# A change to a kernel

A Trainium2 kernel in Tile for eight cores. Each change is traced through the code before it is run; then its result is given, and at the end why.

## The inputs

From the reference program:

~~~python
kernel_name = 'mk_early_fusion_d1_tok_img1024_r4_79979d'
~~~

The reference program's inputs, by name, type and shape, before any split over the cores:

~~~text
x: bfloat16 [16, 3, 96, 96]
txt: bfloat16 [16, 77, 256]
L0_tok_W: bfloat16 [768, 256]
L0_tok_b: bfloat16 [256]
L0_tok_cls_token: bfloat16 [1, 1, 256]
L0_tok_pos_embedding: bfloat16 [1, 37, 256]
L0_tok_gamma: bfloat16 [256]
L0_tok_beta: bfloat16 [256]
L0_attn_W_dq: bfloat16 [128, 256]
L0_attn_W_uq: bfloat16 [256, 128]
L0_attn_W_dkv: bfloat16 [128, 256]
L0_attn_W_uk: bfloat16 [256, 128]
L0_attn_W_uv: bfloat16 [256, 128]
L0_attn_W_o: bfloat16 [256, 256]
L0_ffn_w_gate: bfloat16 [1024, 256]
L0_ffn_w_up: bfloat16 [1024, 256]
L0_ffn_w_down: bfloat16 [256, 1024]
~~~

## The kernel

This version passes the check below.

~~~python
from contextlib import ExitStack
import ml_dtypes
import numpy as np
import concourse.bass as bass
import concourse.tile as tile
from concourse import mybir
F32 = mybir.dt.float32
BF = mybir.dt.bfloat16
HF = mybir.dt.float16
ALU = mybir.AluOpType
ACT = mybir.ActivationFunctionType
AX = mybir.AxisListType
T = 114
E = 256
NH = 16
MAGIC = 1536.0
GROUPS = [list(range(8))]
CORE8 = ("core_a", "core_b", "hbm")
def input_shard_spec():
    return {
        "x": (CORE8, None, None, None),
        "txt": (CORE8, None, None),
        "L0_ffn_w_gate": (CORE8, None),
        "L0_ffn_w_up": (CORE8, None),
        "L0_ffn_w_down": (None, CORE8),
    }
NC_ = 128 + 5 * T
def _positions():
    p0 = np.arange(T)
    p1 = p0.copy()
    p1[:64] = np.arange(64) + 37
    p1[64:101] = np.arange(37)
    return p0, p1
def _consts():
    c = np.zeros((128, NC_), np.float32)
    c[:, :128] = np.eye(128)
    for b, pos in enumerate(_positions()):
        ok = pos[None, :] <= pos[:, None]
        m = np.where(ok, 0.0, -1e30)
        o = 128 + T + 2 * T * b
        c[:T, o : o + T] = m
        c[:T, o + T : o + 2 * T] = m.T
    o = 128
    for i in range(36):
        for r in (1 + i, 65 + i):
            c[i + 1, o + r] = 1
            c[37, o + r] = 1
    for r in (0, 64):
        c[0, o + r] = 1
        c[38, o + r] = 1
    return c.astype(ml_dtypes.bfloat16)
def kernel(tc, ins, outs):
    nc = tc.nc
    out = outs[0]
    W = ins["L0_tok_W"]
    cst_dram = nc.inline_tensor(_consts(), name="cst")
    ET = mybir.EngineType
    with (
        ExitStack() as stack,
        tc.sbuf_pool(name="sb", bufs=1) as sb,
        tc.psum_pool(name="pa", bufs=1) as pa,
    ):
        S = [pa.tile([128, 512], F32, name="S%d" % i) for i in range(4)]
        Q = [pa.tile([128, 512], F32, name="Q%d" % i) for i in range(2)]
        G = [pa.tile([128, 512], F32, name="G%d" % i) for i in range(2)]
        def st_(shape, dt, name):
            return sb.tile(shape, dt, name=name)
        def mm(out, lhsT, rhs, start=True, stop=True):
            nc.tensor.matmul(out, lhsT, rhs, start=start, stop=stop, skip_group_check=True)
        manual = stack.enter_context(ExitStack())
        manual.enter_context(tc.manual_schedule(engines={ET.PE, ET.Activation, ET.DVE, ET.Pool}))
        warm = st_([128, 512], BF, "warm")
        nc.vector.memset(warm[:], 0.0)
        xr = st_([72, 768], BF, "xr")
        nc.sync.dma_start(out=xr[:], in_=ins["x"].rearrange("b c (r p) w -> (b c r) (p w)", p=8))
        cst = st_([128, NC_], BF, "cst")
        nc.scalar.dma_start(out=cst[:, 0 : 128 + T], in_=cst_dram[:, 0 : 128 + T])
        wt = st_([128, 6, E], BF, "wt")
        Wv = W.rearrange("(n q) e -> q n e", q=128)
        nc.sync.dma_start(out=wt[:, 0:3, :], in_=Wv[:, 0:3, :])
        nc.sync.dma_start(out=wt[:, 3:6, :], in_=Wv[:, 3:6, :])
        pbc = st_([39, E], BF, "pbc")
        nc.scalar.dma_start(out=pbc[0:37, :], in_=ins["L0_tok_pos_embedding"][0, :, :])
        nc.gpsimd.dma_start(out=pbc[37:38, :], in_=ins["L0_tok_b"][:].unsqueeze(0))
        nc.gpsimd.dma_start(out=pbc[38:39, :], in_=ins["L0_tok_cls_token"][0, :, :])
        gam = st_([T, E], BF, "gam")
        nc.gpsimd.dma_start(out=gam[:], in_=ins["L0_tok_gamma"][:].partition_broadcast(T))
        tx = st_([T, 2, E], BF, "tx")
        beta = ins["L0_tok_beta"][:]
        txt = ins["txt"]
        fw = st_([128, 3, E], BF, "fw")
        nc.gpsimd.dma_start(out=tx[0:37, 0, :], in_=beta.partition_broadcast(37))
        nc.gpsimd.dma_start(out=fw[:, 0, :], in_=ins["L0_ffn_w_gate"][:, :])
        nc.gpsimd.dma_start(out=tx[64:101, 1, :], in_=beta.partition_broadcast(37))
        nc.gpsimd.dma_start(out=fw[:, 1, :], in_=ins["L0_ffn_w_up"][:, :])
        nc.gpsimd.dma_start(
            out=fw[:, 2, :].rearrange("p (a i) -> p a i", a=2),
            in_=ins["L0_ffn_w_down"].rearrange("(a p) i -> p a i", p=128),
        )
        wuq = st_([128, 2, 128], BF, "wuq")
        nc.sync.dma_start(out=wuq[:], in_=ins["L0_attn_W_uq"].rearrange("(a p) l -> p a l", p=128))
        wdq = st_([128, E], BF, "wdq")
        nc.sync.dma_start(out=wdq[:], in_=ins["L0_attn_W_dq"][:, :])
        nc.scalar.dma_start(out=tx[37:T, 0, :], in_=txt[0, :, :])
        nc.scalar.dma_start(out=tx[0:64, 1, :], in_=txt[1, 0:64, :])
        nc.sync.dma_start(out=tx[101:T, 1, :], in_=txt[1, 64:77, :])
        wuk = st_([128, 2, 128], BF, "wuk")
        nc.sync.dma_start(out=wuk[:], in_=ins["L0_attn_W_uk"].rearrange("(a p) l -> p a l", p=128))
        wdkv = st_([128, E], BF, "wdkv")
        nc.sync.dma_start(out=wdkv[:], in_=ins["L0_attn_W_dkv"][:, :])
        wo = st_([128, 2, E], BF, "wo")
        nc.sync.dma_start(out=wo[:], in_=ins["L0_attn_W_o"].rearrange("(a p) j -> p a j", p=128))
        nc.sync.dma_start(out=cst[:, 128 + T :], in_=cst_dram[:, 128 + T :])
        wuv = st_([128, 2, 128], BF, "wuv")
        nc.gpsimd.dma_start(out=wuv[:], in_=ins["L0_attn_W_uv"].rearrange("(a p) l -> p a l", p=128))
        nc.scalar.preload_act_table_set("natural_log_exp_and_others")
        ident = cst[:, 0:128]
        sel = cst[0:39, 128 : 128 + T]
        o = 128 + T
        maskq = [cst[0:T, o + 2 * T * b : o + 2 * T * b + T] for b in range(2)]
        maskt = [cst[0:T, o + 2 * T * b + T : o + 2 * T * b + 2 * T] for b in range(2)]
        eps = st_([128, 1], F32, "eps")
        nc.vector.memset(eps[:], 1e-5)
        neghalf = st_([128, 1], F32, "neghalf")
        nc.vector.memset(neghalf[:], -0.5)
        onesf = st_([128, 128], F32, "onesf")
        nc.vector.memset(onesf[:], 1.0)
        mq = st_([128, 2, NH, 32], HF, "mq")
        mk = st_([128, 2, NH, 32], HF, "mk")
        xT = st_([128, 12, 37], BF, "xT")
        nc.vector.memset(xT[:, :, 0:1], 0.0)
        nc.vector.memset(mq[:], 0.0)
        nc.vector.memset(mk[:], 0.0)
        negm = [st_([T, NH, 32], BF, "negm%d" % b) for b in range(2)]
        va = [st_([T, NH, 17], HF, "va%d" % b) for b in range(2)]
        for b in range(2):
            nc.vector.memset(negm[b][:], 0.0)
            nc.vector.memset(va[b][:, :, 16:17], 1.0)
        tall = st_([128, 8, 3], F32, "tall")
        wall = [st_([128, 8, E], BF, "wall%d" % t) for t in range(3)]
        oall = [st_([T, 8, n], BF, "oall%d" % i) for i, n in enumerate((E, E))]
        cc = stack.enter_context(
            tc.collective(replica_groups=GROUPS, shared_outs=[t[:] for t in (tall, *wall, *oall)], sems=6)
        )
        fill = Q[0]
        def fillers(n, cols=512):
            for _ in range(n):
                mm(fill[:, 0:cols], warm[:, 0:128], warm[:, 0:cols])
        fillers(5)
        xr2 = st_([72, 6, 8, 16], BF, "xr2")
        nc.vector.tensor_copy(out=xr2[:], in_=xr[:].rearrange("q (p v s) -> q v p s", p=8, v=6))
        for v in range(6):
            mm(
                S[v // 3][:, 72 * (v % 3) : 72 * (v % 3) + 72], xr2[:, v].rearrange("q p s -> q (p s)"),
                ident[0:72, 0:72].rearrange("p (r h) -> p h r", h=2),
            )
        fillers(1)
        for k in range(2):
            nc.vector.tensor_copy(
                out=xT[:, :, 1:].rearrange("p q (r v) -> p q r v", v=6)[:, :, :, 3 * k : 3 * k + 3],
                in_=S[k][:, 0:216].rearrange("p (v q r) -> p q r v", v=3, r=6),
            )
        mm(S[2][0:T, 0:E], sel, pbc[:], True, False)
        for n in range(6):
            c, hf = n // 2, n % 2
            for b in range(2):
                mm(
                    S[2][64 * b : 64 * b + 37, 0:E], xT[:, 6 * hf + 3 * b + c, :],
                    wt[:, n, :], False, n == 5,
                )
        bsel = st_([T, 2], F32, "bsel")
        for b in range(2):
            nc.vector.tensor_reduce(
                out=bsel[:, b : b + 1], in_=ident[0:T, 64 * b : 64 * b + 37], axis=AX.X, op=ALU.add
            )
        nc.vector.tensor_scalar(
            out=bsel[:], in0=bsel[:], scalar1=1e4, scalar2=1e4, op0=ALU.mult, op1=ALU.subtract
        )
        kone = st_([128, 1], F32, "kone")
        nc.vector.tensor_reduce(
            out=kone[:], in_=ident.rearrange("p (i r) -> p i r", r=32)[:, :, 16:17], axis=AX.XY, op=ALU.add
        )
        identh = st_([128, 128], HF, "identh")
        nc.vector.tensor_copy(out=identh[:], in_=ident)
        part = st_([128, 3], F32, "part")
        def absum(i):
            nc.vector.tensor_reduce(
                out=part[:, i : i + 1], in_=fw[:, i, :], axis=AX.X, op=ALU.add, apply_absolute_value=True
            )
        absum(0)
        wuqT = st_([128, E], BF, "wuqT")
        pu_ = G[0]
        for a in range(2):
            mm(pu_[:, 128 * a : 128 * a + 128], wuq[:, a, :], ident)
        nc.scalar.copy(out=wuqT[:], in_=pu_[:, 0:E])
        fillers(1)
        pB = G[1]
        mqT = st_([128, 2, E], HF, "mqT")
        for jb in range(2):
            mm(pB[:, 256 * jb : 256 * jb + 256], wuqT[:, 128 * jb : 128 * jb + 128], wdq[:])
        pA = G[0]
        for cb in range(2):
            mm(pA[:, 256 * cb : 256 * cb + 256], wdq[:, 128 * cb : 128 * cb + 128], wuqT[:])
        wT = st_([128, 3, E], BF, "wT")
        pfw = Q[1]
        def fw_t(i):
            for a in range(2):
                mm(
                    pfw[:, 256 * (i % 2) + 128 * a : 256 * (i % 2) + 128 * a + 128],
                    fw[:, i, 128 * a : 128 * a + 128], ident,
                )
        fillers(1)
        fw_t(0)
        fw_t(1)
        fillers(1)
        h = st_([T, 2, E], F32, "h")
        st0 = st_([T, 6], F32, "st0")
        nc.vector.bn_stats(out=st0[:], in_=S[2][0:T, 0:E])
        mv0 = st_([T, 2], F32, "mv0")
        nc.vector.bn_aggr(out=mv0[:], in_=st0[:])
        t0 = st_([T, E], F32, "t0")
        nc.vector.scalar_tensor_tensor(
            out=t0[:], in0=S[2][0:T, 0:E], scalar=mv0[:, 0:1], in1=gam[:], op0=ALU.subtract, op1=ALU.mult
        )
        rb = st_([T, 2], F32, "rb")
        ln0 = st_([T, 1], F32, "ln0")
        nc.scalar.activation(out=ln0[:], in_=mv0[:, 1:2], func=ACT.Ln, bias=eps[0:T, :])
        def rstd0(b):
            nc.scalar.activation(
                out=rb[:, b : b + 1], in_=ln0[:], func=ACT.Exp, scale=-0.5, bias=bsel[:, b : b + 1]
            )
        rstd0(0)
        nc.scalar.copy(out=mqT[:].rearrange("p k e -> p (k e)"), in_=pB[:])
        rstd0(1)
        x1 = [st_([T, E], HF, "x1%d" % b) for b in range(2)]
        m1 = [st_([T, 2], F32, "m1%d" % b) for b in range(2)]
        s1 = [st_([T, 6], F32, "s1%d" % b) for b in range(2)]
        r1, ln1 = [None, None], [None, None]
        x1T = [st_([128, 2, T], HF, "x1T%d" % b) for b in range(2)]
        def blend(b):
            nc.vector.scalar_tensor_tensor(
                out=h[:, b, :], in0=t0[:], scalar=rb[:, b : b + 1], in1=tx[:, b, :], op0=ALU.mult, op1=ALU.add
            )
        def stats(b):
            nc.vector.bn_stats(out=s1[b][:], in_=h[:, b, :])
            nc.vector.bn_aggr(out=m1[b][:], in_=s1[b][:])
        def rstd1(b):
            ln1[b] = st_([T, 1], F32, "ln1%d" % b)
            r1[b] = st_([T, 1], F32, "r1%d" % b)
            nc.scalar.activation(out=ln1[b][:], in_=m1[b][:, 1:2], func=ACT.Ln, bias=eps[0:T, :])
        def rstd1_exp(b):
            nc.scalar.activation(out=r1[b][:], in_=ln1[b][:], func=ACT.Exp, scale=-0.5)
        def normed(b):
            nc.vector.tensor_scalar(
                out=x1[b][:], in0=h[:, b, :], scalar1=m1[b][:, 0:1], scalar2=r1[b][:], op0=ALU.subtract, op1=ALU.mult
            )
        def x1t(b):
            px = (S[0], G[1])[b]
            for a in range(2):
                mm(px[:, a * T : a * T + T], x1[b][:, 128 * a : 128 * a + 128], identh[0:T, 0:T])
            return px
        def x1_evac(b, px):
            eng = (nc.vector.tensor_copy, nc.scalar.copy)[b]
            eng(out=x1T[b][:].rearrange("p a t -> p (a t)"), in_=px[:, 0 : 2 * T])
        woT = st_([128, 2, E], BF, "woT")
        keffT = st_([128, E], HF, "keffT")
        for kc in range(2):
            for a in range(2):
                mm(
                    S[0][:, 256 * kc + 128 * a : 256 * kc + 128 * a + 128],
                    wo[:, a, 128 * kc : 128 * kc + 128], ident,
                )
        for jb in range(2):
            mm(S[3][:, 0:E], wuk[:, jb, :], mqT[:, jb, :], jb == 0, jb == 1)
        nc.scalar.copy(out=woT[:].rearrange("p k e -> p (k e)"), in_=S[0][:])
        blend(0)
        stats(0)
        rstd1(0)
        rstd1_exp(0)
        nc.scalar.copy(out=keffT[:], in_=S[3][:, 0:E])
        nc.scalar.mul(out=mq[:, :, :, 0:16], in_=pA[:].rearrange("p (k h d) -> p k h d", k=2, d=16), mul=0.25)
        absum(1)
        absum(2)
        def mask(i, m):
            mask_bank(S[i], m)
        def mask_bank(bank, m):
            mm(bank[0:T, 0 : 4 * T], ident[0:T, 0:T], m.unsqueeze(1).to_broadcast([T, 4, T]), True, False)
        mask(1, maskq[0])
        veff = st_([128, E], HF, "veff")
        mv = st_([128, 2, E], HF, "mv")
        for jb in range(2):
            mm(Q[0][:, 0:E], wuv[:, jb, :], woT[:, jb, :], jb == 0, jb == 1)
        normed(0)
        px0 = x1t(0)
        nc.scalar.copy(out=veff[:], in_=Q[0][:, 0:E])
        pD = G[1]
        for cb in range(2):
            mm(pD[:, 256 * cb : 256 * cb + 256], wdkv[:, 128 * cb : 128 * cb + 128], keffT[:])
        mm(S[3][:, 0:3], onesf[:], part[:])
        tot = st_([128, 3], F32, "tot")
        nc.scalar.copy(out=tot[:], in_=S[3][:, 0:3])
        inc = cc.remote_dma_broadcast_einops(tall[:], tot[:], remote_sem=cc.sems[0], repeat="R p f -> S p R f")
        cc.wait_inc(cc.sems[0], inc, acquire=[tall[:]])
        nc.scalar.copy(out=mk[:, :, :, 0:16], in_=pD[:].rearrange("p (k h d) -> p k h d", k=2, d=16))
        for cb in range(2):
            mm(S[2][:, 256 * cb : 256 * cb + 256], wdkv[:, 128 * cb : 128 * cb + 128], veff[:])
        blend(1)
        x1_evac(0, px0)
        qT = [st_([128, 4 * T], HF, "qT%d" % b) for b in range(2)]
        q2 = [st_([128, 4 * T], HF, "q2%d" % b) for b in range(2)]
        kT = [st_([128, 4 * T], HF, "kT%d" % b) for b in range(2)]
        pq, pk = Q, G
        def project(b, m, p):
            for c in range(4):
                for kc in range(2):
                    mm(
                        p[:, c * T : c * T + T], m[:, kc, 4 * c : 4 * c + 4, :].rearrange("p h d -> p (h d)"),
                        x1T[b][:, kc, :], c == 0 and kc == 0, kc == 1,
                    )
        def q_evac(b):
            nc.scalar.copy(out=qT[b][:], in_=pq[b][:, 0 : 4 * T])
        def k_evac(b):
            o, i = kT[b][:], pk[b][:, 0 : 4 * T]
            if b == 0:
                nc.vector.tensor_scalar(out=o, in0=i, scalar1=kone[:], scalar2=None, op0=ALU.add)
            else:
                nc.scalar.activation(out=o, in_=i, func=ACT.Identity, bias=kone[:])
        def vv(b):
            for kc in range(2):
                mm(G[0][0:T, 0:E], x1T[b][:, kc, :], mv[:, kc, :], kc == 0, kc == 1)
        def va_evac(b):
            nc.scalar.copy(
                out=va[b][:, :, 0:16], in_=G[0][0:T, 0:E].rearrange("p (h d) -> p h d", d=16)
            )
        def scores(banks, lhs, rhs):
            for c in range(4):
                ct = slice(c * T, c * T + T)
                for i, bank in banks:
                    r = slice(32 * i, 32 * i + 32)
                    mm(bank[0:T, ct], lhs[r, ct], rhs[r, ct], False, c == 3)
        def row_max(b, i):
            nc.vector.tensor_reduce(
                out=negm[b][:].rearrange("p (c i) r -> p c i r", i=4)[:, :, i, 16],
                in_=S[i][0:T, 0 : 4 * T].rearrange("p (c k) -> p c k", c=4),
                axis=AX.X, op=ALU.max, negate=True,
            )
        def sub_max(b):
            for c in range(4):
                mm(
                    pq[b][:, c * T : c * T + T], negm[b][:, 4 * c : 4 * c + 4, :].rearrange("p h r -> p (h r)"),
                    ident[0:T, 0:T], False, True,
                )
            (nc.scalar.copy, nc.vector.tensor_copy)[b](out=q2[b][:], in_=pq[b][:, 0 : 4 * T])
        ex = [st_([T, 4, 4 * T], BF, "ex%d" % b) for b in range(2)]
        py = G
        def expo(b, i, bank):
            nc.scalar.activation(out=ex[b][:, i, :], in_=bank[0:T, 0 : 4 * T], func=ACT.Exp)
        def pvmm(b, ii):
            for i in ii:
                for c in range(4):
                    hh = 4 * c + i
                    mm(py[b][0:T, 17 * hh : 17 * hh + 17], ex[b][:, i, c * T : c * T + T], va[b][:, hh, :])
        project(0, mq, pq[0])
        project(0, mk, pk[0])
        stats(1)
        rstd1(1)
        nc.vector.tensor_copy(out=wT[:, 0:2, :], in_=pfw[:].rearrange("p (i e) -> p i e", i=2))
        k_evac(0)
        nc.scalar.copy(out=mv[:].rearrange("p k e -> p (k e)"), in_=S[2][:])
        q_evac(0)
        rstd1_exp(1)
        mask(3, maskq[0])
        mask(0, maskq[0])
        mask(2, maskq[0])
        for a in range(2):
            mm(Q[1][:, 128 * a : 128 * a + 128], fw[:, 2, 128 * a : 128 * a + 128], ident)
        nc.scalar.copy(out=wT[:, 2, :], in_=Q[1][:, 0:E])
        wmean = st_([128, 3], F32, "wmean")
        nc.vector.tensor_reduce(out=wmean[:], in_=tall[:].rearrange("p r f -> p f r"), axis=AX.X, op=ALU.add)
        normed(1)
        nc.vector.tensor_scalar(
            out=wmean[:], in0=wmean[:], scalar1=1.0 / (1024 * 256), scalar2=1e-5, op0=ALU.mult, op1=ALU.max
        )
        scores([(i, S[i]) for i in range(4)], qT[0], kT[0])
        px1 = x1t(1)
        x1_evac(1, px1)
        vv(0)
        va_evac(0)
        row_max(0, 0)
        thr = st_([128, 2, 3], F32, "thr")
        for k in range(2):
            nc.vector.tensor_scalar(
                out=thr[:, k, :], in0=wmean[:], scalar1=0.5 - k, scalar2=None, op0=ALU.mult
            )
        for i in range(1, 4):
            row_max(0, i)
        sgn = st_([128, 2, 3, E], BF, "sgn")
        tern = [st_([128, E], BF, "tern%d" % t) for t in range(3)]
        def ternary(eng, i):
            for k in range(2):
                eng.tensor_scalar(
                    out=sgn[:, k, i, :], in0=wT[:, i, :], scalar1=thr[:, k, i : i + 1], scalar2=None,
                    op0=(ALU.is_gt, ALU.is_lt)[k],
                )
            eng.tensor_tensor(out=tern[i][:], in0=sgn[:, 0, i, :], in1=sgn[:, 1, i, :], op=ALU.subtract)
        def share(i):
            inc = cc.remote_dma_broadcast_einops(
                wall[i][:], tern[i][:], remote_sem=cc.sems[1 + i], repeat="R p f -> S p R f"
            )
            cc.wait_inc(cc.sems[1 + i], inc, acquire=[wall[i][:]])
        for i in range(3):
            ternary(nc.gpsimd, i)
            share(i)
        project(1, mq, pq[1])
        q_evac(1)
        project(1, mk, pk[1])
        k_evac(1)
        vv(1)
        va_evac(1)
        for i in (0, 1, 2):
            mask(i, maskq[1])
        scores([(i, S[i]) for i in (0, 1)], qT[1], kT[1])
        row_max(1, 0)
        row_max(1, 1)
        sub_max(0)
        mask(3, maskq[1])
        scores([(i, S[i]) for i in (2, 3)], qT[1], kT[1])
        row_max(1, 2)
        row_max(1, 3)
        mask_bank(S[0], maskt[0])
        mask_bank(Q[0], maskt[0])
        scores([(0, S[0]), (1, Q[0])], kT[0], q2[0])
        expo(0, 0, S[0])
        expo(0, 1, Q[0])
        mask_bank(S[1], maskt[0])
        mask_bank(S[2], maskt[0])
        scores([(2, S[1]), (3, S[2])], kT[0], q2[0])
        expo(0, 2, S[1])
        expo(0, 3, S[2])
        sub_max(1)
        pvmm(0, (0, 1))
        mask_bank(S[3], maskt[1])
        mask_bank(S[0], maskt[1])
        scores([(0, S[3]), (1, S[0])], kT[1], q2[1])
        expo(1, 0, S[3])
        expo(1, 1, S[0])
        mask_bank(Q[0], maskt[1])
        mask_bank(S[1], maskt[1])
        scores([(2, Q[0]), (3, S[1])], kT[1], q2[1])
        expo(1, 2, Q[0])
        expo(1, 3, S[1])
        pvmm(0, (2, 3))
        nc.scalar.preload_act_table(ACT.Silu)
        pvmm(1, range(4))
        h1 = [st_([T, E], F32, "h1%d" % b) for b in range(2)]
        obuf = st_([T, 2, E], BF, "obuf")
        xqT = [st_([128, 2, T], BF, "xqT%d" % b) for b in range(2)]
        sg = [st_([T, 3], F32, "sg%d" % b) for b in range(2)]
        sl = [st_([T, 2, 512], F32, "sl%d" % b) for b in range(2)]
        z = [st_([T, 2, 512], F32, "z%d" % b) for b in range(2)]
        zq = [st_([T, 2, 512], HF, "zq%d" % b) for b in range(2)]
        zT = [st_([128, 8, T], BF, "zT%d" % b) for b in range(2)]
        def small(n, name):
            return st_([T, n], F32, name)
        xqs = [None, None]
        pyv, rs, s2, m2, r2, d, am, qs, qr, sx, ama, rc, qz, sz, sd, pzs = ([None, None] for _ in range(16))
        def alloc(b):
            n = "%d" % b
            pyv[b] = py[b][0:T, 0 : 17 * NH].rearrange("p (h d) -> p h d", d=17)
            rs[b] = small(NH, "rs" + n)
            s2[b], m2[b] = small(6, "s2" + n), small(2, "m2" + n)
            for one, w, nm in (
                (r2, 1, "r2"), (am, 1, "am"), (qs, 1, "qs"), (qr, 1, "qr"), (sx, 1, "sx"), (ama, 2, "ama"),
                (rc, 2, "rc"), (qz, 1, "qz"), (sz, 1, "sz"), (sd, 1, "sd"), (d, E, "d"),
            ):
                one[b] = small(w, nm + n)
            xqs[b] = st_([T, E], HF, "xq" + n)
        def head_sum(b):
            nc.vector.reciprocal(out=rs[b][:], in_=pyv[b][:, :, 16])
        def head_norm(b):
            nc.vector.tensor_tensor(
                out=h1[b][:].rearrange("p (h d) -> p h d", d=16), in0=pyv[b][:, :, 0:16],
                in1=rs[b][:].unsqueeze(2).to_broadcast([T, NH, 16]), op=ALU.mult,
            )
        def resid2(b):
            nc.vector.tensor_add(out=h1[b][:], in0=h1[b][:], in1=h[:, b, :])
        def stats2(b):
            nc.vector.bn_stats(out=s2[b][:], in_=h1[b][:])
        def aggr2(b):
            nc.vector.bn_aggr(out=m2[b][:], in_=s2[b][:])
            nc.gpsimd.tensor_scalar(
                out=r2[b][:], in0=m2[b][:, 1:2], scalar1=1e-5, scalar2=1e-10, op0=ALU.add, op1=ALU.mult
            )
            nc.gpsimd.tensor_tensor(out=r2[b][:], in0=r2[b][:], in1=neghalf[0:T], op=ALU.pow)
        def center2(b):
            nc.vector.tensor_scalar(
                out=d[b][:], in0=h1[b][:], scalar1=m2[b][:, 0:1], scalar2=None, op0=ALU.subtract
            )
        def amax2(b):
            nc.vector.tensor_reduce(out=am[b][:], in_=d[b][:], axis=AX.X, op=ALU.max, apply_absolute_value=True)
        def quant2(b):
            nc.vector.reciprocal(out=qs[b][:], in_=am[b][:])
            nc.vector.tensor_scalar(
                out=qr[b][:], in0=qs[b][:], scalar1=r2[b][:], scalar2=127.0, op0=ALU.min, op1=ALU.mult
            )
            nc.vector.tensor_scalar(
                out=xqs[b][:], in0=d[b][:], scalar1=qr[b][:], scalar2=MAGIC, op0=ALU.mult, op1=ALU.add
            )
            nc.gpsimd.tensor_scalar(
                out=sx[b][:], in0=am[b][:], scalar1=r2[b][:], scalar2=1.0, op0=ALU.mult, op1=ALU.max
            )
            nc.gpsimd.tensor_scalar(
                out=sg[b][:], in0=wmean[0:T, :], scalar1=sx[b][:], scalar2=1e-5 / 127.0, op0=ALU.mult, op1=ALU.mult
            )
        pxq = [None, None]
        def xq_t(b):
            pxq[b] = G[b]
            for a in range(2):
                mm(pxq[b][:, a * T : a * T + T], xqs[b][:, 128 * a : 128 * a + 128], identh[0:T, 0:T])
        def xq_evac(b):
            nc.scalar.activation(
                out=xqT[b][:].rearrange("p a t -> p (a t)"), in_=pxq[b][:, 0 : 2 * T], func=ACT.Copy, bias=-MAGIC
            )
        def gate_up(b, hf):
            for t in range(2):
                for kc in range(2):
                    mm(
                        S[2 * hf + t][0:T, :], xqT[b][:, kc, :],
                        wall[t][:, 4 * hf : 4 * hf + 4, 128 * kc : 128 * kc + 128], kc == 0, kc == 1,
                    )
            nc.scalar.activation(
                out=sl[b][:, hf, :], in_=S[2 * hf][0:T, :], func=ACT.Silu, scale=sg[b][:, 0:1]
            )
        def zmul(b, hf):
            nc.vector.scalar_tensor_tensor(
                out=z[b][:, hf, :], in0=S[2 * hf + 1][0:T, :], scalar=sg[b][:, 1:2], in1=sl[b][:, hf, :],
                op0=ALU.mult, op1=ALU.mult,
            )
        def zmax(b, hf):
            nc.vector.tensor_reduce(
                out=ama[b][:, hf : hf + 1], in_=z[b][:, hf, :], axis=AX.X, op=ALU.max, apply_absolute_value=True
            )
        def zrec(b, hf):
            nc.vector.reciprocal(out=rc[b][:, hf : hf + 1], in_=ama[b][:, hf : hf + 1])
        def zclip(b):
            nc.vector.tensor_scalar(out=rc[b][:, 0:1], in0=rc[b][:, 0:1], scalar1=1e5, scalar2=None, op0=ALU.min)
        def zscale(b):
            nc.vector.tensor_scalar(
                out=qz[b][:], in0=rc[b][:, 1:2], scalar1=rc[b][:, 0:1], scalar2=127.0, op0=ALU.min, op1=ALU.mult
            )
            nc.gpsimd.tensor_scalar(
                out=sz[b][:], in0=ama[b][:, 1:2], scalar1=ama[b][:, 0:1], scalar2=1e-5, op0=ALU.max, op1=ALU.max
            )
            nc.gpsimd.tensor_scalar(
                out=sd[b][:], in0=sz[b][:], scalar1=wmean[0:T, 2:3], scalar2=1.0 / 127.0, op0=ALU.mult, op1=ALU.mult
            )
        def zquant(b):
            zv, zo = (t[b][:].rearrange("p h f -> p (h f)") for t in (z, zq))
            nc.vector.tensor_scalar(
                out=zo[:, 0:640], in0=zv[:, 0:640], scalar1=qz[b][:], scalar2=MAGIC, op0=ALU.mult, op1=ALU.add
            )
            nc.scalar.activation(
                out=zo[:, 640:1024], in_=zv[:, 640:1024], func=ACT.Copy, scale=qz[b][:], bias=MAGIC
            )
        def zq_t(b):
            pzs[b] = Q
            for hf in range(2):
                for a in range(4):
                    mm(pzs[b][hf][:, a * T : a * T + T], zq[b][:, hf, 128 * a : 128 * a + 128], identh[0:T, 0:T])
        def z_evac(b, hf):
            o = zT[b][:, 4 * hf : 4 * hf + 4, :].rearrange("p a t -> p (a t)")
            i = pzs[b][hf][:, 0 : 4 * T]
            if b == 1 and hf == 1:
                nc.vector.tensor_scalar(out=o, in0=i, scalar1=-MAGIC, scalar2=None, op0=ALU.add)
            else:
                nc.scalar.activation(out=o, in_=i, func=ACT.Copy, bias=-MAGIC)
        pd = [None, None]
        def down(b, cols=slice(0, E)):
            pd[b] = G[b if cols.start == 0 else 0]
            n = cols.stop - cols.start
            for a in range(8):
                mm(pd[b][0:T, 0:n], zT[b][:, a, :], wall[2][:, a, cols], a == 0, a == 7)
        def result(b, cols):
            nc.vector.scalar_tensor_tensor(
                out=obuf[:, b, cols], in0=pd[b][0:T, 0 : cols.stop - cols.start], scalar=sd[b][:],
                in1=h1[b][:, cols], op0=ALU.mult, op1=ALU.add,
            )
        def send(b, sem, cols):
            return cc.remote_dma_broadcast_einops(
                oall[b][:, :, cols], obuf[:, b, cols], remote_sem=sem, repeat="R p f -> S p R f"
            )
        def store(b):
            oo = out.rearrange("(r b) t e -> b t r e", b=2)[b]
            if b == 0:
                nc.sync.dma_start(out=oo, in_=oall[b][:])
            else:
                nc.sync.dma_start(out=oo[37:101], in_=oall[b][0:64])
                nc.scalar.dma_start(out=oo[0:37], in_=oall[b][64:101])
                nc.sync.dma_start(out=oo[101:T], in_=oall[b][101:T])
        def fillers2(n, bank):
            for _ in range(n):
                mm(bank[:], warm[:, 0:128], warm[:])
        alloc(0)
        alloc(1)
        head_sum(0)
        head_norm(0)
        resid2(0)
        stats2(0)
        head_sum(1)
        aggr2(0)
        center2(0)
        head_norm(1)
        amax2(0)
        resid2(1)
        quant2(0)
        fillers2(6, Q[1])
        xq_t(0)
        fillers2(2, Q[1])
        stats2(1)
        xq_evac(0)
        gate_up(0, 0)
        gate_up(0, 1)
        aggr2(1)
        center2(1)
        amax2(1)
        quant2(1)
        xq_t(1)
        xq_evac(1)
        zmul(0, 0)
        gate_up(1, 0)
        zmul(0, 1)
        gate_up(1, 1)
        zmax(0, 0)
        zrec(0, 0)
        zmax(0, 1)
        zclip(0)
        zrec(0, 1)
        zmul(1, 0)
        zscale(0)
        zquant(0)
        zmul(1, 1)
        fillers2(2, G[1])
        zq_t(0)
        z_evac(0, 0)
        z_evac(0, 1)
        zmax(1, 0)
        zrec(1, 0)
        zmax(1, 1)
        zclip(1)
        zrec(1, 1)
        down(0)
        zscale(1)
        zquant(1)
        result(0, slice(0, E))
        inc = send(0, cc.sems[4], slice(0, E))
        cc.wait_inc(cc.sems[4], inc, acquire=[oall[0][:]])
        store(0)
        zq_t(1)
        z_evac(1, 0)
        z_evac(1, 1)
        halves = [slice(0, 128), slice(128, 256)]
        inc = 0
        for cols in halves:
            down(1, cols)
            result(1, cols)
            inc += send(1, cc.sems[5], cols)
        cc.wait_inc(cc.sems[5], inc, acquire=[oall[1][:]])
        store(1)
~~~

## The check

Each version is built for the chip and then run in the instruction-level simulator with its race detector on. The run must end, and the outputs must be finite and agree with the reference within bounds. A version can fail by a data race, a semaphore race, a deadlock, NaN or inf, wrong values, a read of memory that it has not written, or a refusal by the build. The simulator fills memory that was never written with NaN and refuses most reads of bytes that still belong to an earlier tile. Tile gives a tile its slot at its first write; tiles of one tag take their slots in the order in which the code first writes them, while other ready work may be reordered; a deadlock over slots is found when the kernel is built.

## Change 1, to the kernel above

~~~diff
--- before.py
+++ after.py
@@ -365,25 +365,30 @@
         stats(1)
         rstd1(1)
         nc.vector.tensor_copy(out=wT[:, 0:2, :], in_=pfw[:].rearrange("p (i e) -> p i e", i=2))
-        k_evac(0)
+        rstd1_exp(1)
         nc.scalar.copy(out=mv[:].rearrange("p k e -> p (k e)"), in_=S[2][:])
         q_evac(0)
-        rstd1_exp(1)
+        normed(1)
         mask(3, maskq[0])
+        px1 = x1t(1)
+        x1_evac(1, px1)
+        k_evac(0)
         mask(0, maskq[0])
         mask(2, maskq[0])
-        for a in range(2):
-            mm(Q[1][:, 128 * a : 128 * a + 128], fw[:, 2, 128 * a : 128 * a + 128], ident)
-        nc.scalar.copy(out=wT[:, 2, :], in_=Q[1][:, 0:E])
         wmean = st_([128, 3], F32, "wmean")
         nc.vector.tensor_reduce(out=wmean[:], in_=tall[:].rearrange("p r f -> p f r"), axis=AX.X, op=ALU.add)
-        normed(1)
         nc.vector.tensor_scalar(
             out=wmean[:], in0=wmean[:], scalar1=1.0 / (1024 * 256), scalar2=1e-5, op0=ALU.mult, op1=ALU.max
         )
         scores([(i, S[i]) for i in range(4)], qT[0], kT[0])
-        px1 = x1t(1)
-        x1_evac(1, px1)
+        project(1, mq, pq[1])
+        for a in range(2):
+            mm(G[0][:, 128 * a : 128 * a + 128], fw[:, 2, 128 * a : 128 * a + 128], ident)
+        nc.scalar.copy(out=wT[:, 2, :], in_=G[0][:, 0:E])
+        q_evac(1)
+        project(1, mk, pk[1])
+        k_evac(1)
+        mask(0, maskq[1])
         vv(0)
         va_evac(0)
         row_max(0, 0)
@@ -411,14 +416,10 @@
         for i in range(3):
             ternary(nc.gpsimd, i)
             share(i)
-        project(1, mq, pq[1])
-        q_evac(1)
-        project(1, mk, pk[1])
-        k_evac(1)
+        mask(1, maskq[1])
         vv(1)
         va_evac(1)
-        for i in (0, 1, 2):
-            mask(i, maskq[1])
+        mask(2, maskq[1])
         scores([(i, S[i]) for i in (0, 1)], qT[1], kT[1])
         row_max(1, 0)
         row_max(1, 1)
@@ -434,11 +435,10 @@
         expo(0, 1, Q[0])
         mask_bank(S[1], maskt[0])
         mask_bank(S[2], maskt[0])
+        sub_max(1)
         scores([(2, S[1]), (3, S[2])], kT[0], q2[0])
         expo(0, 2, S[1])
         expo(0, 3, S[2])
-        sub_max(1)
-        pvmm(0, (0, 1))
         mask_bank(S[3], maskt[1])
         mask_bank(S[0], maskt[1])
         scores([(0, S[3]), (1, S[0])], kT[1], q2[1])
@@ -449,7 +449,7 @@
         scores([(2, Q[0]), (3, S[1])], kT[1], q2[1])
         expo(1, 2, Q[0])
         expo(1, 3, S[1])
-        pvmm(0, (2, 3))
+        pvmm(0, range(4))
         nc.scalar.preload_act_table(ACT.Silu)
         pvmm(1, range(4))
         h1 = [st_([T, E], F32, "h1%d" % b) for b in range(2)]
~~~

### Trace

1. Hunks, in order.
 - (a) `rstd1_exp(1)`, `normed(1)`, `x1t(1)` and `x1_evac(1, px1)` move ahead of `k_evac(0)`: G[1], x1T[1].
 - (b) The third fw transpose moves from Q[1] to G[0], after `scores` of batch 0.
 - (c) Both batch 1 projections and their evacuations move up: Q[1], G[1], qT[1], kT[1].
 - (d) `mask(0, maskq[1])` now stands before `vv(0)`; masks 1 and 2 follow the ternary block: S[0], S[1], S[2].
 - (e) `sub_max(1)` moves between batch 0's second mask pair and its scores: Q[1], q2[1].
 - (f) `pvmm(0, ...)` becomes one `range(4)` call after all exponentials: G[0].

2. (a) G[1] last held `pD`, read by the copy into `mk[:, :, :, 0:16]`, which precedes `project(0, mk, pk[0])`. `x1t(1)` may therefore write it. `normed(1)` needs m1[1] from `stats(1)` and r1[1] from `rstd1_exp(1)`; both are written above. `k_evac(0)` still reads G[0], which nothing in between writes.

3. (b) Can the fw transpose destroy keys in G[0]? `k_evac(0)` precedes it, and `scores` reads kT[0] in SBUF. For a=0 columns 0:128 are written, for a=1 columns 128:256. Each carries start; the Trainium skill's PSUM page says the clear touches bits and not data, so the a=0 block survives. The copy `in_=G[0][:, 0:E]` follows, then `vv(0)` overwrites G[0] with start on kc=0. wT[:, 2] is ready before `ternary(nc.gpsimd, 2)`.

4. (c) Q[1] held `pfw`, drained by the wT copy before `project(1, mq, pq[1])`. G[1] held px1, drained by `x1_evac(1, px1)` before `project(1, mk, pk[1])`. x1T[1] is written by that evacuation. kT[1] and qT[1] are separate from batch 0's tiles. `vv(1)` comes after `va_evac(0)`, so G[0] is free there.

5. (d) Does the early mask reach S[0] while it is still needed? The order is `scores([(i, S[i]) for i in range(4)], qT[0], kT[0])`, then `mask(0, maskq[1])` with start True over columns 0:456, then `row_max(0, 0)` reading S[0][0:T, 0:456]. The batch 0 scores of group 0 are overwritten before their maximum is read. Tile orders the accesses as written, so this is no race: `row_max(0, 0)` reads the mask alone.

6. What value results? maskq[1] is 0 where `pos[None, :] <= pos[:, None]`, else -1e30. The diagonal is always allowed, so every row maximum is 0 and negm[0] for heads 0, 4, 8 and 12 is zero. All written, all finite.

7. Where does that go? `sub_max(0)` adds negm[0] to row 32i+16 of Q[0]; q2 takes it, and kT row 16 is one by `kone`. The second scoring thus computes s - 0 rather than s - max for i=0. `expo(0, 0, S[0])` gives exp(s), and `head_sum` divides by the sum from the ones column of va. A row shift cancels in that quotient, so the output is unchanged up to bf16 rounding unless exp overflows (s near 88) or a whole row underflows. Score size depends on the drawn weights, whose setup is not printed; qT, kT and the composed weights are fp16, which suggests moderate values.

8. Is batch 1 in S[0] harmed? `scores([(i, S[i]) for i in (0, 1)], qT[1], kT[1])` accumulates with start False onto that same mask; nothing else writes S[0] between. S[1] and S[2] get their masks after the `for i in range(1, 4)` row maxima, and S[3] later still, so the other groups keep true maxima.

9. (e) `sub_max(1)` needs all four `row_max(1, i)`; the last, `row_max(1, 3)`, is earlier. It accumulates on Q[1], untouched since `project(1, mq, pq[1])`. S[1] and S[2] masks are other banks, so no bits are cleared between mask and scores.

10. (f) ex[0] is complete and not rewritten; G[0] was drained by `va_evac(1)`. Batch 1's py is G[1], drained by `k_evac(1)`. Nothing in the printed order makes an engine wait on a later instruction, and no remote semaphore count changes.

11. Weighing: the one real slip is the lost maximum of group 0 in batch 0. It is ordered and finite, and the division by column 16 in `head_norm` closes it for ordinary scores. Only very large scores would turn it into inf or NaN. The forecast is a pass, with that reservation.

Verdict before the run: it passes the check (chance of passing: 72 in 100).

### Result

The version produced NaN or inf.

~~~text
concourse.bass_interp.WorkerFailure: Worker process crashed during simulation: 1 (exit code 1), 2 (exit code 1), 3 (exit code 1), 4 (exit code 1), 5 (exit code 1), 6 (exit code 1), 7 (exit code 1), 8 (exit code 1)
Worker 1 raised bass_rust.NonfiniteError: dt.float32@S0_100_set:[[512, 114], [1, 456]]_acted has 4805 nonfinite elements, 9.243228685749463%
(The other workers' errors are in this exception's `raised`, and on stderr.)
~~~

## Trying a fix

Steps 5 and 7 found it. The message's 114 by 456 view of S0 is what `expo(0, 0, S[0])` reads; 4805 of 51984 results are 9.243 percent. `row_max(0, 0)` must read before `mask(0, maskq[1])` writes, so only that mask moves.

~~~diff
--- before.py
+++ after.py
@@ -389,8 +389,8 @@
         project(1, mk, pk[1])
         k_evac(1)
-        mask(0, maskq[1])
         vv(0)
         va_evac(0)
         row_max(0, 0)
+        mask(0, maskq[1])
         thr = st_([128, 2, 3], F32, "thr")
         for k in range(2):
~~~

`row_max(0, 0)` now reads batch 0's scores, so negm[0] and q2[0] carry the true maximum for heads 0, 4, 8 and 12. The mask waits for that read, which waits only on earlier work, and batch 1 still accumulates on it. The early projections, G[0] reuse and merged `pvmm` stay. The remaining risk is a second fault hidden by the early stop; the bank reuse recounted from the code shows none. Chance of passing: 93 in 100.

The patched version passed the check.

The run confirms that the change passes once `row_max(0, 0)` reads S[0] before `mask(0, maskq[1])`; it was not run on a chip. The patch cures the fault and gives up only the mask's place ahead of `vv(0)`. `expo(1, 1, S[0])` reads the same 114 by 456 view, but its operands depend on negm[1] and not on negm[0], and the patch changes only negm[0] of group 0. The nonfinite values are therefore those of `expo(0, 0, S[0])`.

## Why change 1 failed

The rule is in the code: a maximum must be read before its bank is restarted. Before the change, all four batch 0 row maxima preceded any batch 1 mask.

On a chip the harm is real too (not run): the order of writes is the same, and a score past the fp32 range of exp gives Inf or a clamped value, so these heads' softmax is wrong.

The trace in hindsight. Steps 5 and 6 found the lost maximum correctly. Step 7 then excused it: "which suggests moderate values". That was assumed. An fp16 tile holds values up to 65504, so the dtype of qT, kT and the weights says nothing about staying below 88. That a row shift cancels in the quotient holds only while every exponential is finite, and step 7 had no bound on the scores.

The printed code pointed the other way: it takes `row_max` for every group and scores each batch twice, with `sub_max` between, to keep the exponent at or below about 0. Step 11 repeats the error with "the division by column 16 in `head_norm` closes it for ordinary scores": the sentence holds under its condition, but nothing printed shows that the scores are ordinary. With Inf in a row, the reciprocal is 0 and Inf times 0 is NaN. The input setup is not printed, so the exact size of the scores could not be known, but a lost maximum with no bound on the scores called for a forecast of NaN or inf.

To carry over. When a mask or other restart of a PSUM bank is moved earlier, check that every read of the old contents, the softmax row maximum above all, stands before it in the code. That a row shift cancels in the quotient makes a lost maximum harmless only if the scores are bounded so that exp does not overflow and no row sum vanishes.
